# A change to a kernel

A Trainium2 kernel in raw Bass. Each change is traced through the code before it is run; then its result is given, and at the end why.

## The inputs

From the reference program:

~~~python
kernel_name = 'mk_gnn_resnorm_d2_gnn_r8_7e9587'
~~~

The reference program's inputs, by name, type and shape:

~~~text
x: float32 [12500, 96]
src: int32 [212500]
dst: int32 [212500]
edge_attr_96: float32 [212500, 96]
L0_gnn_W: float32 [96, 96]
L0_gnn_b: float32 [96]
L1_gnn_Wq: float32 [96, 96]
L1_gnn_bq: float32 [96]
L1_gnn_Wk: float32 [96, 96]
L1_gnn_bk: float32 [96]
L1_gnn_We: float32 [96, 96]
L1_gnn_be: float32 [96]
L1_gnn_Wv: float32 [96, 96]
L1_gnn_bv: float32 [96]
~~~

## The kernel

This version passes the check below. Parts that the changes do not touch are left out, as marked.

~~~python
from contextlib import ExitStack
import concourse.bass as bass
from concourse import mybir
from concourse.alu_op_type import AluOpType as ALU
FP32 = mybir.dt.float32
I32 = mybir.dt.int32
ACT = mybir.ActivationFunctionType
AX = mybir.AxisListType
DVE_ENGINE = mybir.EngineType.DVE
PE_ENGINE = mybir.EngineType.PE
POOL_ENGINE = mybir.EngineType.Pool
ACT_ENGINE = mybir.EngineType.Activation
SP_ENGINE = mybir.EngineType.SP
P = 128
NODES, EDGES, D, HEADS = 12500, 212500, 96, 8
HD = D // HEADS
NT = -(-NODES // P)
ET = -(-EDGES // P)
G = 4
NG = -(-ET // G)
TAIL_ROWS = -(-(EDGES - (ET - 1) * P) // 32) * 32
WIN = 64
CT = 4
CN = CT * P
FULL = -(-NT // CT) - 1
NC = FULL + min(2, NT - FULL * CT)
PER = -(-(CN * EDGES) // (NODES * G * P))
LAG = 4
RINGC = 4
RN = RINGC * CN
SW = RN + WIN
SLOTS = RINGC * CT
W0 = 2 * D
R0 = 8
R1 = 6
RO = 4
RE = 4
QA = 3
PACE = 3
XP = 7
XN = NT // XP
HV = HD + 1
W1 = HEADS * HV
KV = D + W1
TINY = 1e-37
LIMIT = 64.0
EPS_MSG, EPS_LN, EPS_Z, CLIP = 1e-7, 1e-5, 1e-6, 5.0
def tiles_of_group(g):
    return min(G, ET - g * G)
def first_tile(c):
    return c * CT if c <= FULL else NT - 1
def tiles_of_chunk(c):
    return min(CT, (NT if c == NC - 1 else NT - 1) - c * CT) if c <= FULL else 1
def last_group(c):
    if c < FULL:
        return min(PER * (c + 1) + (LAG if c < FULL - 1 else 0), NG - 1)
    return NG - 1 if c == NC - 1 else (NT - 1) * EDGES // (NODES * G)
WIDE = {"turn": 1, "copy": 2, "out": 3, "stats": 4, "root": 4, "norm": 6, "turn_x1": 7, "copy_x1": 7, "project": 8,
        "evict": 8, "turn1": 2, "quot1": 2, "stats1": 3, "norm1": 5, "root1": 5}
NEAR = {"turn": 0, "copy": 0, "out": 1, "stats": 2, "root": 1, "norm": 3, "turn_x1": 3, "copy_x1": 2, "project": 3,
        "evict": 3, "turn1": 1, "quot1": 1, "stats1": 2, "norm1": 3, "root1": 3}
def wraps(c):
    return 0 < c <= FULL and c % RINGC == 0
def stage(c, name):
    return last_group(c) + (WIDE if c < FULL - 1 else NEAR)[name]
def build(nc, x, src_pt, dst_pt, first, ids, edge_t, w0, wqkv, we, out):
    ctx = ExitStack()
    with ctx:
        def sb(name, shape, dt=FP32):
            return ctx.enter_context(nc.sbuf_tensor(name, shape, dt))
        def ps(name, shape, dt=FP32):
            return ctx.enter_context(nc.psum_tensor(name, shape, dt))
        def sem(name):
            return ctx.enter_context(nc.semaphore(name))
        query = nc.dram_tensor("query", (NT * P + P, D), FP32, kind="Internal").ap()
        key_value = nc.dram_tensor("key_value", (NT * P, KV), FP32, kind="Internal").ap()
        state0 = nc.dram_tensor("state0", (NT * P, 3 * D), FP32, kind="Internal").ap()
        state1 = nc.dram_tensor("state1", (NT * P, W1), FP32, kind="Internal").ap()
        projection = nc.dram_tensor("projection", (P, D), FP32, kind="Internal").ap()
        x1 = sb("x1", [P, NT, D])
        sums0 = sb("sums0", [P, SLOTS * W0])
        sums1 = sb("sums1", [W1, SW])
        rows = sb("rows", [P, R1, G, KV])
        src_i = sb("src_i", [P, NG * G], I32)
        rel = sb("rel", [P, NG, G])
        lane = sb("lane", [P, NG, G])
        base = sb("base", [P, NG], I32)
        slot = sb("slot", [1, NG], I32)
        halves = sb("halves", [1, NG, 2], I32)
        done_to = sb("done_to", [P, (NG // PER + 2) * PER], I32)
        ahead = sb("ahead", [P, NG])
        ex = sb("ex", [P, 2, G, 2 * D])
        onehot = sb("onehot", [P, RO, G, P])
        onehot_t = sb("onehot_t", [P, 2, 2, P])
        ea = sb("ea", [D + 1, RE, G, P])
        qw = sb("qw", [P, RE, 2 * D])
        prod = sb("prod", [P, 2, G, D])
        score = sb("score", [P, 2, G, HEADS])
        vals = sb("vals", [P, 2, G, W1])
        merged = sb("merged", [P, CT, D])
        mt = sb("mt", [D + 1, CN])
        x1t = sb("x1t", [D + 1, CN])
        qkv = sb("qkv", [P, 2, CT, D + KV])
        ys = sb("ys", [P, CT, D])
        outs = sb("outs", [P, 2, CT, D])
        bn = sb("bn", [P, CT, 6])
        mv = sb("mv", [P, CT, 2])
# ... lines 108 to 116 left out
        w0_sb = sb("w0_sb", [D + 1, D])
        wqkv_sb = sb("wqkv_sb", [D + 1, D + KV])
        we_sb = sb("we_sb", [D + 1, D])
        xmax = sb("xmax", [P, XP])
        both = sb("both", [P, 2])
        lim = sb("lim", [P, 4])
        top1 = sb("top1", [1, 4])
        gneg = sb("gneg", [P, 1])
        flag = sb("flag", [1, 1], I32)
        xr = rows[:, :, :, :].rearrange("p a b c -> p (a b c)")[:, 0:R0 * G * D].rearrange(
            "p (a b c) -> p a b c", b=G, c=D)
        dst_i = qkv[:, :, :, :].rearrange("p a b c -> p (a b c)")[:, 0:NG * G].bitcast(I32)
        line = qkv[0:1, :, :, :].rearrange("p a b c -> p (a b c)")
        e_ids = line[:, 0:2 * P].bitcast(I32)
        e_state, e_row, e_diff, e_query, e_proj, e_prod = (
            line[:, lo:hi] for lo, hi in ((3 * D, 6 * D), (6 * D, 6 * D + KV), (9 * D, 11 * D), (11 * D, 12 * D),
                                          (12 * D, 13 * D), (13 * D, 14 * D)))
        onehot1 = onehot[:, :, :, :].rearrange("p a b c -> p (a b c)")[:, 0:RO * G * WIN].rearrange(
            "p (a b c) -> p a b c", b=G, c=WIN)
        banks = ps("banks", [P, 8, 512])
        ps_sum0 = [banks[:, b, 0:W0] for b in range(2)]
        ps_lane = [banks[:, b, W0:W0 + P] for b in range(2)]
        ps_mt = banks[0:D, 2, :]
        ps_relu = [banks[:, 6 + b, 0:G * D].rearrange("p (a b) -> p a b", b=D) for b in range(2)]
        ps_y = banks[:, 2, 0:CT * D].rearrange("p (a b) -> p a b", b=D)
        ps_merged = banks[:, 3, 0:CT * D].rearrange("p (a b) -> p a b", b=D)
        ps_xt = banks[0:D, 3, :]
        ps_qkv = [banks[:, 4 + b, 0:D + KV] for b in range(2)]
        ps_misc = banks[:, 7, :]
        ps_e = [banks[:, b, 0:G * D] for b in range(2)]
        ps_q = [banks[:, 2 + b, 0:G * D] for b in range(2)]
        ps_t = banks[:, 4, 0:2 * P]
        ps_sum1 = [banks[0:W1, 5 + b, 0:WIN] for b in range(2)]
        ps_iota = [banks[:, 5 + b, WIN:2 * WIN] for b in range(2)]
        ps_exp = [banks[:, 5 + b, 2 * WIN:2 * WIN + G * HEADS].rearrange("p (a b) -> p a b", b=HEADS)
                  for b in range(2)]
        ps_z = banks[:, 7, 0:CT * W1].rearrange("p (a b) -> p a b", b=W1)
        s_src = [sem(f"s_src{b}") for b in range(2)]
        s_dst = sem("s_dst")
# ... lines 156 to 170 left out
        s_p = sem("s_p")
        s_oh = sem("s_oh")
        s_lane = sem("s_lane")
        s_sum = sem("s_sum")
        s_add = sem("s_add")
# ... lines 176 to 247 left out
        why = "first nodes of the groups are node numbers, and the ring's columns are below its length"
        def irregular(engine, kind):
            engine.wait_ge(s_flag, 1)
            return nc.values_load_multi_w_load_instructions(
                flag[0:1, 0:1], engines=[kind], min_val=0, max_val=1,
                skip_runtime_bounds_check_because="it is 0 or 1")[1][0]
        def group_values(kind, table, g, top):
            n = min(4, NG - g)
            return nc.values_load_multi_w_load_instructions(
                table[0:1, g:g + n], engines=[kind], min_val=0, max_val=top,
                skip_runtime_bounds_check_because=why)[1]
        def ring(c):
            return (first_tile(c) % SLOTS) * P
        def slots(c, n):
            lo = (first_tile(c) % SLOTS) * W0
            return sums0[:, lo:lo + n * W0].rearrange("p (k c) -> p k c", c=W0)
        block = ctx.enter_context(nc.Block())
        @block.sync
        def _(sp):
            def store_tables(c):
                b, n = c % 2, tiles_of_chunk(c)
                sp.wait_ge(s_ev, first_tile(c) + n)
                lo, hi = first_tile(c) * P, (first_tile(c) + n) * P
                sp.dma_start(key_value[lo:hi, :].rearrange("(k p) c -> p k c", p=P),
                             qkv[:, b, 0:n, D:D + KV]).then_inc(s_kvw[b], 16)
                sp.dma_start(query[lo:hi, :].rearrange("(k p) c -> p k c", p=P),
                             qkv[:, b, 0:n, 0:D]).then_inc(s_qrw[b], 16)
            def store_out(c):
                b, n = c % 2, tiles_of_chunk(c)
                sp.wait_ge(s_y2, c + 1)
                sp.dma_start(out[:, first_tile(c):first_tile(c) + n, :], outs[:, b, 0:n, :]).then_inc(s_out[b], 16)
            def tables_written():
                for b in range(2):
                    sp.wait_ge(s_kvw[b], 16 * ((NC + 1 - b) // 2))
                    sp.wait_ge(s_qrw[b], 16 * ((NC + 1 - b) // 2))
            sp.dma_start(src_i[:, 0:R0 * G], src_pt[:, 0:R0 * G]).then_inc(s_src[0], 16)
            sp.dma_start(dst_i[:, :], dst_pt).then_inc(s_dst, 16)
            sp.dma_start(base[:, :], first.to_broadcast([P, NG])).then_inc(s_dst, 16)
            sp.dma_start(src_i[:, R0 * G:NG * G], src_pt[:, R0 * G:NG * G]).then_inc(s_src[1], 16)
            for b in range(XP):
                sp.dma_start(x1[:, b * XN:(b + 1) * XN, :], x[b * XN * P:(b + 1) * XN * P, :].rearrange(
# ... lines 289 to 317 left out
            with sp.If(1 - irregular(sp, SP_ENGINE)):
                def load_edges(g):
                    r, n = g % RE, tiles_of_group(g)
                    if g >= RE:
                        sp.wait_ge(s_ee, g - RE + 1)
                    sp.dma_start(ea[0:D, r, 0:n, :], edge_t[g].rearrange("c (k e) -> c k e", e=P)[:, 0:n, :]
                                 ).then_inc(s_ea[r], 16)
                def load_queries(g, node):
                    r = g % RE
                    if g >= RE:
                        sp.wait_ge(s_qe, g - RE + 1)
                    for half in range(2):
                        sp.dma_start(qw[half * WIN:(half + 1) * WIN, r, half * D:(half + 1) * D],
                                     query[bass.ds(node, WIN), :]).then_inc(s_qw[r], 16)
                for g in range(RE):
                    load_edges(g)
# ... lines 334 to 352 left out
            with sp.If(irregular(sp, SP_ENGINE)):
                flat0 = state0.rearrange("(k p) c -> p k c", p=P)
                flat1 = state1.rearrange("(k p) c -> p k c", p=P)
                sp.dma_start(flat0, zeros[:, :].unsqueeze(1).to_broadcast([P, NT, 3 * D])).then_inc(s_prep, 16)
                sp.dma_start(flat1, zeros[:, 0:W1].unsqueeze(1).to_broadcast([P, NT, W1])).then_inc(s_prep, 16)
                sp.wait_ge(s_prep, 32)
                edge_by_edge([(e_row[:, 0:D], x, "src"), (e_state, state0, "dst")], s_eids, s_load, s_new,
# ... lines 360 to 368 left out
                def project(g, k):
                    sp.dma_start(ea[0:D, 0, 0, :], edge_t[bass.ds(g, 1)].rearrange("a c n -> (a c) n")
                                 [:, k * P:(k + 1) * P]).then_inc(s_tin1, 16)
                    sp.wait_ge(s_pcp, g * G + (k + 1))
                    sp.nop(nofuse=True)
                    sp.dma_start(projection, prod[:, 0, 0, :]).then_inc(s_pst, 16)
                    sp.wait_ge(s_pst, g * (16 * G) + 16 * (k + 1))
                    sp.nop(nofuse=True)
# ... lines 377 to 379 left out
                for c in range(NC):
# ... lines 381 to 383 left out
                    with nc.allow_non_contiguous_dma(reason="the ordered path turns its rows over"):
                        sp.dma_start(sums1[:, ring(c):ring(c) + n],
                                     state1[lo:lo + n, :].rearrange("n c -> c n")).then_inc(s_back1, 16)
                    store_out(c)
                sp.nop(nofuse=True)
# ... lines 389 to 391 left out
        def _(pool):
            pool.iota(iota_i[:, :], pattern=[[1, P]], base=0, channel_multiplier=0).then_inc(s_const, 1)
            pool.memset(ident[:, :], 1.0).then_inc(s_const, 1)
            pool.wait_ge(s_const, 2)
            pool.affine_select(out=ident[:, :], in_=ident[:, :], compare_op=ALU.is_equal, fill=0.0,
                               base=0, pattern=[[-1, P]], channel_multiplier=1).then_inc(s_const, 1)
            pool.iota(done_to[:, :], pattern=[[CN, NG // PER + 2], [0, PER]], base=-CN,
                      channel_multiplier=0).then_inc(s_const, 1)
            def gather_tile(g, u, r, to, table, s):
                n = TAIL_ROWS if g * G + u == ET - 1 else P
                pool.indirect_dma_start(
                    out=to[0:n, r, u, :], out_offset=None, in_=table,
                    in_offset=bass.IndirectOffsetOnAxis(ap=src_i[0:n, g * G + u:g * G + u + 1], axis=0)
                ).then_inc(s, 16)
            def gather(g, r, to, table, s):
                for u in range(tiles_of_group(g)):
                    gather_tile(g, u, r, to, table, s)
            pool.wait_ge(s_src[0], 16)
            for g in range(R0):
                gather(g, g, xr, x, s_row[g])
            pool.wait_ge(s_src[1], 16)
            with pool.If(1 - irregular(pool, POOL_ENGINE)):
                for g in range(R0, NG):
                    pool.wait_ge(s_sum, min(g - PACE, 2 * (g - R0)) + 1)
                    gather(g, g % R0, xr, x, s_row[g % R0])
                for b in range(2):
                    pool.wait_ge(s_kvw[b], 16 * ((NC + 1 - b) // 2))
                for g in range(NG):
                    if g < PACE:
                        gather(g, g % R1, rows, key_value, s_row1[g % R1])
                    else:
                        pool.wait_ge(s_sum1, g - PACE + 1)
                        gather_tile(g, 0, g % R1, rows, key_value, s_row1[g % R1])
                        marks = ((s_tr1, g - PACE + 3), (s_ee, g - PACE + 3), (s_qe, g - PACE + 3))
                        for u in range(1, tiles_of_group(g)):
                            s_mark, n_done = marks[u - 1]
                            pool.wait_ge(s_mark, n_done)
                            gather_tile(g, u, g % R1, rows, key_value, s_row1[g % R1])
                pool.nop(nofuse=True)
        @block.tensor
        def _(pe):
            pe.wait_ge(s_const, 4)
            pe.wait_ge(s_both, 2)
            for j in range(2):
                last = nc.tensor.transpose(ps_misc[0:1, j * P:(j + 1) * P], both[:, j:j + 1], ident[:, :])
            last.then_inc(s_flat, 1)
            pe.wait_ge(s_top, 1)
# ... lines 439 to 441 left out
            def turn_merged(c):
                pe.wait_ge(s_msg, c + 1)
                if c:
                    pe.wait_ge(s_yx, c)
                for u in range(tiles_of_chunk(c)):
                    last = nc.tensor.transpose(ps_mt[:, u * P:(u + 1) * P], merged[:, u, :], ident[:, :])
                last.then_inc(s_mtr, 1)
            def nodes_out(c):
                if c == 0:
                    pe.wait_ge(s_wi, 1)
                pe.wait_ge(s_mt, c + 1)
                for u in range(tiles_of_chunk(c)):
                    last = nc.tensor.matmul(ps_y[:, u, :], mt[:, u * P:(u + 1) * P], w0_sb[:, :], start=True, stop=True)
                last.then_inc(s_y, 1)
            def turn_nodes(c):
                pe.wait_ge(s_norm, c + 1)
                if c:
                    pe.wait_ge(s_x1t, c)
                for u in range(tiles_of_chunk(c)):
                    last = nc.tensor.transpose(ps_xt[:, u * P:(u + 1) * P], x1[:, first_tile(c) + u, :], ident[:, :])
                last.then_inc(s_xtr, 1)
            def project_nodes(c):
                pe.wait_ge(s_x1t, c + 1)
                for u in range(tiles_of_chunk(c)):
                    k = first_tile(c) + u
                    if k >= 2:
                        pe.wait_ge(s_ev, k - 1)
                    nc.tensor.matmul(ps_qkv[k % 2], x1t[:, u * P:(u + 1) * P], wqkv_sb[:, :],
                                     start=True, stop=True).then_inc(s_qkv, 1)
            def turn_sums(c, n_added):
                pe.wait_ge(s_add1, n_added)
                if wraps(c):
                    pe.wait_ge(s_fold1, c // RINGC)
                if c:
                    pe.wait_ge(s_quot, c)
                for u in range(tiles_of_chunk(c)):
                    lo = ring(c) + u * P
                    last = nc.tensor.transpose(ps_z[:, u, :], sums1[:, lo:lo + P], ident[0:W1, 0:W1])
                last.then_inc(s_z, 1)
            with pe.If(1 - irregular(pe, PE_ENGINE)):
                def sum_rows(g):
                    b, r, n = g % 2, g % RO, tiles_of_group(g)
                    pe.wait_ge(s_p, g + 1)
                    for u in range(n):
                        last = nc.tensor.matmul(ps_sum0[b], onehot[:, r, u, :], ex[:, b, u, :],
                                                start=u == 0, stop=u == n - 1)
                    last.then_inc(s_sum, 1)
                def node_stages(at):
                    for c in range(NC):
                        if stage(c, "turn") == at:
                            turn_merged(c)
                        if stage(c, "out") == at:
                            nodes_out(c)
                        if stage(c, "turn_x1") == at:
                            turn_nodes(c)
                        if stage(c, "project") == at:
                            project_nodes(c)
                for g in range(NG):
                    sum_rows(g)
                    node_stages(g - 1)
                for at in range(NG - 1, NG + 9):
                    node_stages(at)
                pe.wait_ge(s_add, NG)
                pe.wait_ge(s_norm, NC)
                pe.wait_ge(s_x1t, NC)
                pe.wait_ge(s_ev, NT)
                def edge_products(g):
                    b, r = g % 2, g % RE
                    pe.wait_ge(s_ea[r], 16 * (g // RE + 1))
                    for u in range(tiles_of_group(g)):
                        last = nc.tensor.matmul(ps_e[b][:, u * D:(u + 1) * D], ea[:, r, u, :], we_sb[:, :],
                                                start=True, stop=True)
                    last.then_inc(s_ee, 1)
                def query_rows(g):
                    b, r = g % 2, g % RE
                    pe.wait_ge(s_oht, g + 1)
                    pe.wait_ge(s_qw[r], 32 * (g // RE + 1))
                    for j in range(2):
                        last = nc.tensor.matmul(ps_q[b][:, 2 * j * D:2 * (j + 1) * D], onehot_t[:, b, j, :],
                                                qw[:, r, :], start=True, stop=True)
                    last.then_inc(s_qe, 1)
                def turn_onehot(g):
                    if g < 2:
                        pe.wait_ge(s_oh1, g + 1)
                    if g == 1:
                        pe.wait_ge(s_oht, g)
                    for j in range(2):
                        last = nc.tensor.transpose(
                            ps_t[:, j * P:(j + 1) * P],
                            onehot1[:, g % RO, 2 * j:2 * j + 2, :].rearrange("p a b -> p (a b)"), ident[:, :])
                    last.then_inc(s_tr1, 1)
                def sum_values(g):
                    b, n = g % 2, tiles_of_group(g)
                    pe.wait_ge(s_vals, g + 1)
                    for u in range(n):
                        last = nc.tensor.matmul(ps_sum1[b], vals[:, b, u, :], onehot1[:, g % RO, u, :],
                                                start=u == 0, stop=u == n - 1)
                    last.then_inc(s_sum1, 1)
# ... lines 540 to 572 left out
        def _(act):
            def copy_merged(c):
                n = tiles_of_chunk(c) * P
                act.wait_ge(s_mtr, c + 1)
                if c:
                    act.wait_ge(s_y, c)
                nc.scalar.copy(mt[0:D, 0:n], ps_mt[:, 0:n]).then_inc(s_mt, 1)
            def root(c):
                n = tiles_of_chunk(c)
                act.wait_ge(s_var, c + 1)
                if c:
                    act.wait_ge(s_norm, c)
                nc.scalar.activation(std[:, 0:n], inv[:, 0:n], ACT.Sqrt).then_inc(s_std, 1)
            def copy_turned(c):
                n = tiles_of_chunk(c) * P
                act.wait_ge(s_xtr, c + 1)
                if c:
                    act.wait_ge(s_qkv, first_tile(c))
                nc.scalar.copy(x1t[0:D, 0:n], ps_xt[:, 0:n]).then_inc(s_x1t, 1)
            def copy_projected(c, n):
                if c >= 2:
                    act.wait_ge(s_kvw[c % 2], 16 * (c // 2))
                    act.wait_ge(s_qrw[c % 2], 16 * (c // 2))
                for u in range(n):
                    k = first_tile(c) + u
                    act.wait_ge(s_qkv, k + 1)
                    nc.scalar.copy(qkv[:, c % 2, u, :], ps_qkv[k % 2]).then_inc(s_ev, 1)
            def root1(c):
                n = tiles_of_chunk(c)
                act.wait_ge(s_var1, c + 1)
                nc.scalar.activation(std[:, 0:n], inv[:, 0:n], ACT.Sqrt).then_inc(s_std1, 1)
            act.wait_ge(s_init, 1)
            nc.scalar.activation(warm[:, :], zeros[0:1, 0:1], ACT.Exp)
            with act.If(1 - irregular(act, ACT_ENGINE)):
                def relu_rows(g):
                    b, r, n = g % 2, g % R0, tiles_of_group(g)
                    act.wait_ge(s_row[r], 16 * G * (g // R0) + 16 * n)
                    if g >= 2:
                        act.wait_ge(s_sum, g - 1)
                    nc.scalar.activation(ps_relu[b][:, 0:n, :], xr[:, r, 0:n, :], ACT.Relu).then_inc(s_relu, 1)
                def exp_rows(g):
                    b, n = g % 2, tiles_of_group(g)
                    act.wait_ge(s_relu, g + 1)
                    nc.scalar.activation(ex[:, b, 0:n, 0:D], ps_relu[b][:, 0:n, :], ACT.Exp,
                                         bias=gneg[:, :]).then_inc(s_exp, 1)
                def node_stages(at):
                    for c in range(NC):
                        if stage(c, "copy") == at:
                            copy_merged(c)
                        if stage(c, "root") == at:
                            root(c)
                        if stage(c, "copy_x1") == at:
                            copy_turned(c)
                        if stage(c, "evict") == at:
                            copy_projected(c, tiles_of_chunk(c) - (c == NC - 1))
                act.wait_ge(s_gneg, 1)
                for g in range(NG):
                    relu_rows(g)
                    exp_rows(g)
                    node_stages(g - 2)
                for at in range(NG - 2, NG + 9):
                    node_stages(at)
                def copy_onehot(g):
                    act.wait_ge(s_tr1, g + 1)
                    nc.scalar.copy(onehot_t[:, g % 2, :, :].rearrange("p a b -> p (a b)"), ps_t).then_inc(s_oht, 1)
                def exp_scores(g):
                    b, n = g % 2, tiles_of_group(g)
                    act.wait_ge(s_clip, g + 1)
                    nc.scalar.activation(ps_exp[b][:, 0:n, :], score[:, b, 0:n, :], ACT.Exp).then_inc(s_exp1, 1)
                copy_onehot(0)
                copy_onehot(1)
                for g in range(NG):
                    exp_scores(g)
                    if g + 2 < NG:
                        copy_onehot(g + 2)
                    for c in range(NC):
# ... lines 649 to 654 left out
            with act.If(irregular(act, ACT_ENGINE)):
                with act.Fori(0, NG * G * P) as n:
                    act.wait_ge(s_diff, n + 1)
                    nc.scalar.activation(e_diff, e_diff, ACT.Exp).then_inc(s_eexp, 1)
                for c in range(NC):
                    copy_merged(c)
# ... lines 661 to 663 left out
                with act.Fori(0, NG * G) as t:
                    act.wait_ge(s_proj, t + 1)
                    nc.scalar.copy(prod[:, 0, 0, :], ps_e[0][:, 0:D]).then_inc(s_pcp, 1)
                    with act.Fori(0, P) as u:
                        act.wait_ge(s_clip1, t * P + u + 1)
                        nc.scalar.activation(e_prod[:, 0:HEADS], e_prod[:, 0:HEADS], ACT.Exp).then_inc(s_eexp1, 1)
                for c in range(NC):
                    root1(c)
                act.nop(nofuse=True)
        @block.vector
        def _(dve):
            chain = [0]
            def link(ins):
                chain[0] += 1
                ins.then_inc(s_dve, 1)
                dve.wait_ge(s_dve, chain[0])
            V = nc.vector
# ... lines 681 to 689 left out
            V.memset(both[:, :], 0.0)
            V.memset(onehot[:, :, :, :], 0.0).then_inc(s_init, 1)
            every = sums0[:, :].rearrange("p (k c) -> p k c", c=W0)
            V.memset(every[:, :, 0:D], TINY)
            V.memset(every[:, :, D:W0], 0.0).then_inc(s_zero, 1)
            V.memset(sums1[:, :], 0.0).then_inc(s_zero1, 1)
            dve.wait_ge(s_const, 4)
# ... lines 697 to 712 left out
            V.tensor_copy(lane[:, :, :], lane[:, :, :].bitcast(I32))
            V.tensor_scalar(halves[:, :, 1], base[0:1, :], 7, SLOTS - 1, ALU.arith_shift_right, ALU.bitwise_and)
            link(V.tensor_scalar(halves[:, :, 0], halves[:, :, 0], 7, SLOTS - 1, ALU.arith_shift_right,
                                 ALU.bitwise_and))
            V.tensor_scalar(halves[:, :, :], halves[:, :, :], W0, None, ALU.mult)
            V.tensor_reduce(lim[:, 0:1], rel[:, :, :], AX.XY, ALU.max)
            V.tensor_reduce(lim[:, 1:2], rel[:, :, :], AX.XY, ALU.min)
            V.tensor_reduce(lim[:, 2:3], ahead[:, :], AX.X, ALU.max)
            link(V.tensor_reduce(lim[:, 3:4], ahead[:, :], AX.X, ALU.min))
            V.tensor_scalar(lim[:, 0:1], lim[:, 0:1], float(WIN - 1), None, ALU.is_gt)
            V.tensor_scalar(lim[:, 1:2], lim[:, 1:2], 0.0, None, ALU.is_lt)
            V.tensor_scalar(lim[:, 2:3], lim[:, 2:3], float(RN - WIN - CN), None, ALU.is_gt)
            link(V.tensor_scalar(lim[:, 3:4], lim[:, 3:4], 0.0, None, ALU.is_lt))
            dve.wait_ge(s_init, 1)
            V.tensor_reduce(both[:, 1:2], lim[:, :], AX.X, ALU.max).then_inc(s_both, 1)
            def make_onehot0(g):
                n = tiles_of_group(g)
                V.tensor_tensor(onehot[:, g % RO, 0:n, :], ps_lane[(g + 1) % 2].unsqueeze(1).to_broadcast([P, n, P]),
                                lane[:, g, 0:n].unsqueeze(2).to_broadcast([P, n, P]), ALU.is_equal).then_inc(s_oh, 1)
            def make_onehot1(g):
                n = tiles_of_group(g)
                V.tensor_tensor(onehot1[:, g % RO, 0:n, :], ps_iota[g % 2].unsqueeze(1).to_broadcast([P, n, WIN]),
                                rel[:, g, 0:n].unsqueeze(2).to_broadcast([P, n, WIN]), ALU.is_equal).then_inc(s_oh1, 1)
            for b in range(XP):
                dve.wait_ge(s_x[b], 16)
                last = V.tensor_reduce(xmax[:, b:b + 1], x1[:, b * XN:(b + 1) * XN, :], AX.XY, ALU.max)
            link(last)
            V.tensor_reduce(both[:, 0:1], xmax[:, :], AX.X, ALU.max).then_inc(s_both, 1)
            dve.wait_ge(s_flat, 1)
            link(V.tensor_reduce(top1[:, 0:2], ps_misc[0:1, 0:2 * P].rearrange("p (a b) -> p a b", b=P), AX.X, ALU.max))
            V.tensor_scalar(top1[:, 2:3], top1[:, 0:1], 0.0, -1.0, ALU.max, ALU.mult).then_inc(s_top, 1)
            link(V.tensor_scalar(top1[:, 3:4], top1[:, 0:1], LIMIT, None, ALU.is_gt))
            V.tensor_tensor(flag[:, :], top1[:, 3:4], top1[:, 1:2], ALU.max).then_inc(s_flag, 1)
            dve.wait_ge(s_spread, 1)
            V.tensor_copy(gneg[:, :], ps_misc[:, 2 * P:2 * P + 1]).then_inc(s_gneg, 1)
            def scale_weights():
                dve.wait_ge(s_w, 64)
                V.tensor_scalar(wqkv_sb[:, 0:D], wqkv_sb[:, 0:D], float(HD) ** -0.5, None, ALU.mult).then_inc(s_wi, 1)
            def messages(c):
                n = tiles_of_chunk(c)
# ... lines 753 to 759 left out
                dve.wait_ge(s_ma, 2 * c + 1)
                V.tensor_tensor(held, held, weighted, ALU.mult).then_inc(s_ma, 1)
                dve.wait_ge(s_ma, 2 * c + 2)
                V.tensor_tensor(to, held, x1[:, first_tile(c):first_tile(c) + n, :], ALU.add).then_inc(s_msg, 1)
                if first_tile(c) + SLOTS < NT:
                    V.memset(total, TINY)
                    V.memset(weighted, 0.0).then_inc(s_zero, 1)
            def node_stats(c):
                n = tiles_of_chunk(c)
                dve.wait_ge(s_y, c + 1)
                if c:
                    dve.wait_ge(s_norm, c)
                V.tensor_tensor(ys[:, 0:n, :], ps_y[:, 0:n, :], x1[:, first_tile(c):first_tile(c) + n, :], ALU.add).then_inc(s_yx, 1)
                dve.wait_ge(s_yx, c + 1)
                for u in range(n):
# ... lines 775 to 780 left out
                dve.wait_ge(s_ag, c + 1)
                V.tensor_scalar(inv[:, 0:n], mv[:, 0:n, 1], EPS_LN, None, ALU.add).then_inc(s_ve, 1)
                dve.wait_ge(s_ve, c + 1)
                V.reciprocal(inv[:, 0:n], inv[:, 0:n]).then_inc(s_var, 1)
            def node_norm(c):
                dve.wait_ge(s_std, c + 1)
                for u in range(tiles_of_chunk(c)):
                    last = V.tensor_scalar(x1[:, first_tile(c) + u, :], ys[:, u, :], mv[:, u, 0:1], std[:, u:u + 1],
                                           ALU.subtract, ALU.mult)
                last.then_inc(s_norm, 1)
            def quotients(c):
# ... lines 792 to 796 left out
                z = ps_z[:, 0:n, :].rearrange("p k (h e) -> p k h e", e=HV)
                V.tensor_scalar(zr[:, 0:n, :], z[:, :, :, HD], EPS_Z, None, ALU.add).then_inc(s_zr, 1)
                dve.wait_ge(s_zr, 2 * c + 1)
                V.reciprocal(zr[:, 0:n, :], zr[:, 0:n, :]).then_inc(s_zr, 1)
                dve.wait_ge(s_zr, 2 * c + 2)
                V.tensor_tensor(ys[:, 0:n, :].rearrange("p k (h d) -> p k h d", d=HD),
                                z[:, :, :, 0:HD],
                                zr[:, 0:n, :].unsqueeze(3).to_broadcast([P, n, HEADS, HD]), ALU.mult).then_inc(s_quot, 1)
                dve.wait_ge(s_quot, c + 1)
                V.tensor_tensor(ys[:, 0:n, :], ys[:, 0:n, :], x1[:, first_tile(c):first_tile(c) + n, :], ALU.add).then_inc(s_res, 1)
            def out_stats(c):
                n = tiles_of_chunk(c)
# ... lines 809 to 816 left out
                dve.wait_ge(s_ag1, c + 1)
                V.tensor_scalar(inv[:, 0:n], mv[:, 0:n, 1], EPS_LN, None, ALU.add).then_inc(s_ve1, 1)
                dve.wait_ge(s_ve1, c + 1)
                V.reciprocal(inv[:, 0:n], inv[:, 0:n]).then_inc(s_var1, 1)
            def out_norm(c):
                dve.wait_ge(s_std1, c + 1)
                if c >= 2:
                    dve.wait_ge(s_out[c % 2], 16 * (c // 2))
                for u in range(tiles_of_chunk(c)):
                    last = V.tensor_scalar(outs[:, c % 2, u, :], ys[:, u, :], mv[:, u, 0:1], std[:, u:u + 1],
                                           ALU.subtract, ALU.mult)
                last.then_inc(s_y2, 1)
            with dve.If(1 - irregular(dve, DVE_ENGINE)):
                def weigh_rows(g):
                    b, n = g % 2, tiles_of_group(g)
                    dve.wait_ge(s_exp, g + 1)
                    V.scalar_tensor_tensor(out=ex[:, b, 0:n, D:2 * D], in0=ps_relu[b][:, 0:n, :], scalar=EPS_MSG,
                                           in1=ex[:, b, 0:n, 0:D], op0=ALU.add, op1=ALU.mult).then_inc(s_p, 1)
                def add_rows(g, low, high):
                    dve.wait_ge(s_sum, g + 1)
                    if g:
                        dve.wait_ge(s_add, g)
                    else:
                        dve.wait_ge(s_zero, 1)
                    acc = sums0[0:WIN, bass.ds(low, W0)]
                    V.tensor_tensor(acc, acc, ps_sum0[g % 2][0:WIN, :], ALU.add)
                    acc = sums0[WIN:P, bass.ds(high, W0)]
                    V.tensor_tensor(acc, acc, ps_sum0[g % 2][WIN:P, :], ALU.add).then_inc(s_add, 1)
                def copy_projected_end():
                    c, u, k = NC - 1, tiles_of_chunk(NC - 1) - 1, NT - 1
                    if c >= 2:
                        dve.wait_ge(s_kvw[c % 2], 16 * (c // 2))
                        dve.wait_ge(s_qrw[c % 2], 16 * (c // 2))
                    dve.wait_ge(s_qkv, k + 1)
                    V.tensor_copy(qkv[:, c % 2, u, :], ps_qkv[k % 2]).then_inc(s_ev, 1)
                def node_stages(at):
                    for c in range(NC):
                        if last_group(c) == at:
                            dve.wait_ge(s_add, at + 1)
                            messages(c)
                        if stage(c, "stats") == at:
                            node_stats(c)
                        if stage(c, "norm") == at:
                            node_norm(c)
                for b in range(2):
                    V.tensor_copy(ps_lane[b], iota_w[:, :]).then_inc(s_lane, 1)
                dve.wait_ge(s_lane, 2)
                make_onehot0(0)
                make_onehot0(1)
                for g in range(NG + 1):
                    if g < NG:
                        weigh_rows(g)
                    if g == R0:
                        scale_weights()
                    if g:
                        if (g - 1) % 2 == 0:
                            m = 2 * min(2, NG - g + 1)
                            ats = nc.values_load_multi_w_load_instructions(
                                halves[0:1, g - 1:g - 1 + m // 2, :].rearrange("p a b -> p (a b)"),
                                engines=[DVE_ENGINE], min_val=0, max_val=(SLOTS - 1) * W0,
                                skip_runtime_bounds_check_because=why)[1]
                        k = 2 * ((g - 1) % 2)
                        add_rows(g - 1, ats[k], ats[k + 1])
                    if g + 2 < NG:
                        make_onehot0(g + 2)
                    if g:
                        node_stages(g - 1)
                for at in range(NG, NG + 7):
                    node_stages(at)
                copy_projected_end()
                def key_products(g):
                    b, r, n = g % 2, g % R1, tiles_of_group(g)
                    dve.wait_ge(s_row1[r], 16 * G * (g // R1) + 16 * n)
                    dve.wait_ge(s_qe, g + 1)
                    V.tensor_tensor(prod[:, b, 0:n, :], rows[:, r, 0:n, 0:D],
                                    ps_q[b][:, 0:n * D].rearrange("p (a b) -> p a b", b=D), ALU.mult).then_inc(s_pk, 1)
                def weigh_values(g):
                    b, r, n = g % 2, g % R1, tiles_of_group(g)
                    dve.wait_ge(s_exp1, g + 1)
                    V.tensor_tensor(vals[:, b, 0:n, :].rearrange("p a (h e) -> p a h e", e=HV),
                                    rows[:, r, 0:n, D:KV].rearrange("p a (h e) -> p a h e", e=HV),
                                    ps_exp[b][:, 0:n, :].unsqueeze(3).to_broadcast([P, n, HEADS, HV]),
                                    ALU.mult).then_inc(s_vals, 1)
                def edge_scores(g):
                    b, n = g % 2, tiles_of_group(g)
                    dve.wait_ge(s_pk, g + 1)
                    V.tensor_tensor(prod[:, b, 0:n, :], prod[:, b, 0:n, :],
                                    ps_e[b][:, 0:n * D].rearrange("p (a b) -> p a b", b=D), ALU.mult).then_inc(s_pe, 1)
                def add_values(g, at):
                    dve.wait_ge(s_sum1, g + 1)
                    if g:
                        dve.wait_ge(s_add1, g)
                    else:
                        dve.wait_ge(s_zero1, 1)
                    acc = sums1[:, bass.ds(at, WIN)]
                    V.tensor_tensor(acc, acc, ps_sum1[g % 2], ALU.add).then_inc(s_add1, 1)
                def head_sums(g):
                    b, n = g % 2, tiles_of_group(g)
                    dve.wait_ge(s_pe, g + 1)
                    V.tensor_reduce(score[:, b, 0:n, :], prod[:, b, 0:n, :].rearrange("p a (h d) -> p a h d", d=HD),
                                    AX.X, ALU.add).then_inc(s_red, 1)
                def clip_scores(g):
                    b, n = g % 2, tiles_of_group(g)
                    dve.wait_ge(s_red, g + 1)
                    V.tensor_scalar(score[:, b, 0:n, :], score[:, b, 0:n, :], -CLIP, CLIP, ALU.max,
                                    ALU.min).then_inc(s_clip, 1)
                def fold_ring1(c):
                    dve.wait_ge(s_add1, last_group(c) + 1)
                    link(V.tensor_tensor(sums1[:, 0:WIN], sums1[:, 0:WIN], sums1[:, RN:SW], ALU.add))
                    V.memset(sums1[:, RN:SW], 0.0).then_inc(s_fold1, 1)
                def out_stages(at):
                    for c in range(NC):
                        if last_group(c) == at and wraps(c):
                            fold_ring1(c)
                        if stage(c, "quot1") == at:
                            quotients(c)
                        if stage(c, "stats1") == at:
                            out_stats(c)
                        if stage(c, "norm1") == at:
                            out_norm(c)
                dve.wait_ge(s_sum, NG)
                dve.wait_ge(s_norm, NC)
                dve.wait_ge(s_ev, NT)
                for b in range(2):
                    V.tensor_copy(ps_iota[b], iota_w[:, 0:WIN]).then_inc(s_iota, 1)
                dve.wait_ge(s_iota, 2)
                make_onehot1(0)
# ... lines 944 to 962 left out
            with dve.If(irregular(dve, DVE_ENGINE)):
# ... lines 964 to 966 left out
                with dve.Fori(0, NG * G * P) as n:
                    dve.wait_ge(s_load, n * 32 + 32)
                    V.tensor_scalar(m, m, 0.0, EPS_MSG, ALU.max, ALU.add).then_inc(s_one, 1)
                    dve.wait_ge(s_one, n * 5 + 1)
                    V.tensor_tensor(e_prod, top, m, ALU.max).then_inc(s_one, 1)
# ... lines 972 to 978 left out
                    V.tensor_tensor(weighted, weighted, e_diff[:, 0:D], ALU.mult)
                    V.tensor_tensor(m, m, e_diff[:, D:2 * D], ALU.mult).then_inc(s_one, 1)
                    dve.wait_ge(s_one, n * 5 + 4)
                    V.tensor_tensor(weight, weight, e_diff[:, D:2 * D], ALU.add).then_inc(s_one, 1)
                    V.tensor_tensor(weighted, weighted, m, ALU.add).then_inc(s_new, 1)
                    dve.wait_ge(s_one, n * 5 + 5)
                for c in range(NC):
# ... lines 986 to 994 left out
                with dve.Fori(0, NG * G * P) as n:
                    dve.wait_ge(s_load1, n * 64 + 64)
                    V.tensor_tensor(e_query, e_query, e_row[:, 0:D], ALU.mult).then_inc(s_one1, 1)
                    dve.wait_ge(s_one1, n * 4 + 1)
                    V.tensor_tensor(e_query, e_query, e_proj, ALU.mult).then_inc(s_one1, 1)
                    dve.wait_ge(s_one1, n * 4 + 2)
                    V.tensor_reduce(e_score, e_query.rearrange("p (h d) -> p h d", d=HD), AX.X, ALU.add).then_inc(s_one1, 1)
                    dve.wait_ge(s_one1, n * 4 + 3)
                    V.tensor_scalar(e_score, e_score, -CLIP, CLIP, ALU.max, ALU.min).then_inc(s_clip1, 1)
                    dve.wait_ge(s_eexp1, n + 1)
                    V.tensor_tensor(e_row[:, D:KV].rearrange("p (h e) -> p h e", e=HV),
                                    e_row[:, D:KV].rearrange("p (h e) -> p h e", e=HV),
                                    e_score.unsqueeze(2).to_broadcast([1, HEADS, HV]), ALU.mult).then_inc(s_one1, 1)
                    dve.wait_ge(s_one1, n * 4 + 4)
                    V.tensor_tensor(e_state[:, 0:W1], e_state[:, 0:W1], e_row[:, D:KV], ALU.add).then_inc(s_new1, 1)
                for c in range(NC):
                    if wraps(c):
# ... lines 1012 to 1016 left out
def kernel(x, src, dst, edge_attr_96, L0_gnn_W, L0_gnn_b, L1_gnn_Wq, L1_gnn_bq, L1_gnn_Wk, L1_gnn_bk,
# ... lines 1018 to 1042 left out
    aps = [nc.dram_tensor(k, v.shape, mybir.dt.from_np(v.dtype), kind="ExternalInput").ap()
           for k, v in arrays.items()]
    out = nc.dram_tensor("out", (P, NT, D), FP32, kind="ExternalOutput").ap()
# ... lines 1046 to 1049 left out
~~~

## The check

Each version is built for the chip and then run in the instruction-level simulator with its race detector on. The run must end, and the outputs must be finite and agree with the reference within bounds. A version can fail by a data race, a semaphore race, a deadlock, NaN or inf, wrong values, a read of memory that it has not written, or a refusal by the build. The simulator fills memory that was never written with NaN and refuses most reads of bytes that still belong to an earlier tile. The race detector takes semaphore waits and drains, with what follows from them, as order. Queue order serves between TensorE's matmuls and transposes, except in the row-tile case below; on another engine it does not order a compute instruction's write after an earlier compute instruction's read, whatever the distance. It also counts as data races, when nothing orders them, two engines on one PSUM bank and 32-partition quadrant, reads included; two matmuls from different row tiles of one tiling mode into one bank and quadrant; and two Pool instructions in which different Q7 cores both read or both write the same 16 partitions, the cores being counted from each operand's start partition. A wait on an engine's compute instruction covers its earlier compute instructions. Most reads of SBUF or PSUM bytes last written under another tensor's name are refused, padding included.

## Change 1, to the kernel above

~~~diff
--- before.py
+++ after.py
@@ -37,6 +37,9 @@
 RE = 4
 QA = 3
 PACE = 3
+RX = 4
+BACK = 3
+PACE0 = 5
 XP = 7
 XN = NT // XP
 HV = HD + 1
@@ -89,7 +92,7 @@
         halves = sb("halves", [1, NG, 2], I32)
         done_to = sb("done_to", [P, (NG // PER + 2) * PER], I32)
         ahead = sb("ahead", [P, NG])
-        ex = sb("ex", [P, 2, G, 2 * D])
+        ex = sb("ex", [P, RX, G, 2 * D])
         onehot = sb("onehot", [P, RO, G, P])
         onehot_t = sb("onehot_t", [P, 2, 2, P])
         ea = sb("ea", [D + 1, RE, G, P])
@@ -134,7 +137,7 @@
         onehot1 = onehot[:, :, :, :].rearrange("p a b c -> p (a b c)")[:, 0:RO * G * WIN].rearrange(
             "p (a b c) -> p a b c", b=G, c=WIN)
         banks = ps("banks", [P, 8, 512])
-        ps_sum0 = [banks[:, b, 0:W0] for b in range(2)]
+        ps_sum0 = [banks[:, b, lo:lo + W0] for b, lo in ((0, 0), (1, 0), (4, D + KV), (5, D + KV))]
         ps_lane = [banks[:, b, W0:W0 + P] for b in range(2)]
         ps_mt = banks[0:D, 2, :]
         ps_relu = [banks[:, 6 + b, 0:G * D].rearrange("p (a b) -> p a b", b=D) for b in range(2)]
@@ -412,7 +415,7 @@
             pool.wait_ge(s_src[1], 16)
             with pool.If(1 - irregular(pool, POOL_ENGINE)):
                 for g in range(R0, NG):
-                    pool.wait_ge(s_sum, min(g - PACE, 2 * (g - R0)) + 1)
+                    pool.wait_ge(s_sum, min(g - PACE0, 2 * (g - R0)) + 1)
                     gather(g, g % R0, xr, x, s_row[g % R0])
                 for b in range(2):
                     pool.wait_ge(s_kvw[b], 16 * ((NC + 1 - b) // 2))
@@ -480,7 +483,7 @@
                 last.then_inc(s_z, 1)
             with pe.If(1 - irregular(pe, PE_ENGINE)):
                 def sum_rows(g):
-                    b, r, n = g % 2, g % RO, tiles_of_group(g)
+                    b, r, n = g % RX, g % RO, tiles_of_group(g)
                     pe.wait_ge(s_p, g + 1)
                     for u in range(n):
                         last = nc.tensor.matmul(ps_sum0[b], onehot[:, r, u, :], ex[:, b, u, :],
@@ -498,8 +501,8 @@
                             project_nodes(c)
                 for g in range(NG):
                     sum_rows(g)
-                    node_stages(g - 1)
-                for at in range(NG - 1, NG + 9):
+                    node_stages(g - BACK)
+                for at in range(NG - BACK, NG + 9):
                     node_stages(at)
                 pe.wait_ge(s_add, NG)
                 pe.wait_ge(s_norm, NC)
@@ -608,12 +611,14 @@
                     b, r, n = g % 2, g % R0, tiles_of_group(g)
                     act.wait_ge(s_row[r], 16 * G * (g // R0) + 16 * n)
                     if g >= 2:
-                        act.wait_ge(s_sum, g - 1)
+                        act.wait_ge(s_p, g - 1)
                     nc.scalar.activation(ps_relu[b][:, 0:n, :], xr[:, r, 0:n, :], ACT.Relu).then_inc(s_relu, 1)
                 def exp_rows(g):
                     b, n = g % 2, tiles_of_group(g)
                     act.wait_ge(s_relu, g + 1)
-                    nc.scalar.activation(ex[:, b, 0:n, 0:D], ps_relu[b][:, 0:n, :], ACT.Exp,
+                    if g >= RX:
+                        act.wait_ge(s_sum, g - RX + 1)
+                    nc.scalar.activation(ex[:, g % RX, 0:n, 0:D], ps_relu[b][:, 0:n, :], ACT.Exp,
                                          bias=gneg[:, :]).then_inc(s_exp, 1)
                 def node_stages(at):
                     for c in range(NC):
@@ -629,8 +634,8 @@
                 for g in range(NG):
                     relu_rows(g)
                     exp_rows(g)
-                    node_stages(g - 2)
-                for at in range(NG - 2, NG + 9):
+                    node_stages(g - BACK - 1)
+                for at in range(NG - BACK - 1, NG + 9):
                     node_stages(at)
                 def copy_onehot(g):
                     act.wait_ge(s_tr1, g + 1)
@@ -727,7 +732,7 @@
             V.tensor_reduce(both[:, 1:2], lim[:, :], AX.X, ALU.max).then_inc(s_both, 1)
             def make_onehot0(g):
                 n = tiles_of_group(g)
-                V.tensor_tensor(onehot[:, g % RO, 0:n, :], ps_lane[(g + 1) % 2].unsqueeze(1).to_broadcast([P, n, P]),
+                V.tensor_tensor(onehot[:, g % RO, 0:n, :], ps_lane[int(g % RX == 1)].unsqueeze(1).to_broadcast([P, n, P]),
                                 lane[:, g, 0:n].unsqueeze(2).to_broadcast([P, n, P]), ALU.is_equal).then_inc(s_oh, 1)
             def make_onehot1(g):
                 n = tiles_of_group(g)
@@ -830,8 +835,8 @@
                 def weigh_rows(g):
                     b, n = g % 2, tiles_of_group(g)
                     dve.wait_ge(s_exp, g + 1)
-                    V.scalar_tensor_tensor(out=ex[:, b, 0:n, D:2 * D], in0=ps_relu[b][:, 0:n, :], scalar=EPS_MSG,
-                                           in1=ex[:, b, 0:n, 0:D], op0=ALU.add, op1=ALU.mult).then_inc(s_p, 1)
+                    V.scalar_tensor_tensor(out=ex[:, g % RX, 0:n, D:2 * D], in0=ps_relu[b][:, 0:n, :], scalar=EPS_MSG,
+                                           in1=ex[:, g % RX, 0:n, 0:D], op0=ALU.add, op1=ALU.mult).then_inc(s_p, 1)
                 def add_rows(g, low, high):
                     dve.wait_ge(s_sum, g + 1)
                     if g:
@@ -839,9 +844,9 @@
                     else:
                         dve.wait_ge(s_zero, 1)
                     acc = sums0[0:WIN, bass.ds(low, W0)]
-                    V.tensor_tensor(acc, acc, ps_sum0[g % 2][0:WIN, :], ALU.add)
+                    V.tensor_tensor(acc, acc, ps_sum0[g % RX][0:WIN, :], ALU.add)
                     acc = sums0[WIN:P, bass.ds(high, W0)]
-                    V.tensor_tensor(acc, acc, ps_sum0[g % 2][WIN:P, :], ALU.add).then_inc(s_add, 1)
+                    V.tensor_tensor(acc, acc, ps_sum0[g % RX][WIN:P, :], ALU.add).then_inc(s_add, 1)
                 def copy_projected_end():
                     c, u, k = NC - 1, tiles_of_chunk(NC - 1) - 1, NT - 1
                     if c >= 2:
@@ -862,25 +867,25 @@
                     V.tensor_copy(ps_lane[b], iota_w[:, :]).then_inc(s_lane, 1)
                 dve.wait_ge(s_lane, 2)
                 make_onehot0(0)
-                make_onehot0(1)
-                for g in range(NG + 1):
+                for g in range(NG + BACK):
                     if g < NG:
                         weigh_rows(g)
                     if g == R0:
                         scale_weights()
-                    if g:
-                        if (g - 1) % 2 == 0:
-                            m = 2 * min(2, NG - g + 1)
+                    h = g - BACK
+                    if h >= 0:
+                        if h % 2 == 0:
+                            m = min(2, NG - h)
                             ats = nc.values_load_multi_w_load_instructions(
-                                halves[0:1, g - 1:g - 1 + m // 2, :].rearrange("p a b -> p (a b)"),
+                                halves[0:1, h:h + m, :].rearrange("p a b -> p (a b)"),
                                 engines=[DVE_ENGINE], min_val=0, max_val=(SLOTS - 1) * W0,
                                 skip_runtime_bounds_check_because=why)[1]
-                        k = 2 * ((g - 1) % 2)
-                        add_rows(g - 1, ats[k], ats[k + 1])
-                    if g + 2 < NG:
-                        make_onehot0(g + 2)
-                    if g:
-                        node_stages(g - 1)
+                        k = 2 * (h % 2)
+                        add_rows(h, ats[k], ats[k + 1])
+                    if g + 1 < NG:
+                        make_onehot0(g + 1)
+                    if h >= 0:
+                        node_stages(h)
                 for at in range(NG, NG + 7):
                     node_stages(at)
                 copy_projected_end()
~~~

### Trace

1. The hunks, in diff order.
   - Constants RX = 4, BACK = 3, PACE0 = 5 are added.
   - `ex` goes from 2 to 4 slots of [G, 2*D].
   - `ps_sum0` becomes four views: banks 0 and 1 at column 0, banks 4 and 5 at column 296.
   - The Pool gather's wait on `s_sum` uses PACE0.
   - `sum_rows` indexes `ex` and `ps_sum0` by g % 4.
   - PE node stages run at g - 3.
   - `relu_rows` waits on `s_p` in place of `s_sum`.
   - `exp_rows` gains a wait on `s_sum` and writes `ex[g % 4]`.
   - ACT node stages run at g - 4.
   - `make_onehot0` reads `ps_lane[int(g % RX == 1)]`.
   - `weigh_rows` and `add_rows` index by g % 4.
   - The DVE loop adds group h = g - 3, makes one-hot g + 1, and regroups the `halves` loads.

2. Space. `ex` grows by 2*4*192*4 = 6144 bytes per partition. The large printed tensors come to about 170 KB (x1 37632, rows 19200, sums0 12288, ex 12288 and so on), against about 208 KiB usable. In PSUM, 296 + 192 = 488 columns, inside the 512 of a bank. Each matmul output stays in one bank, so this fits.

3. Is an `ex` slot rewritten too early? `exp_rows(g)` waits for `s_sum` >= g - 3, so `sum_rows(g-4)` has finished: g = 4 waits for 1, g = 415 waits for 412. `weigh_rows(g)` waits `s_exp` >= g + 1 and so follows. The `ex` ring closes.

4. `ps_relu` and `xr`. `relu_rows(g)` waits `s_p` >= g - 1, which is `weigh_rows(g-2)`, the last reader of bank 6 + g%2. The Pool gather for g = 8 waits 1, for g = 9 waits min(4, 2) + 1 = 3, and for g = 100 waits 96. Slot g % 8 was read by `relu_rows(g-8)`, which precedes `sum_rows(g-8)` through `s_exp` and `s_p`. Those counts are enough.

5. Reuse of a sum bank. `sum_rows(g)` writes the view of group g - 4. It waits `s_p` >= g + 1. On DVE `add_rows(g-4)` is in iteration g - 1, ahead of `weigh_rows(g)`, and a wait on an engine's compute instruction covers its earlier compute instructions. This is ordered too.

6. `onehot` slots. `sum_rows(g)` reads slot g % 4, made in DVE iteration g - 1 before `weigh_rows(g)`, so `s_p` covers it. `make_onehot0(g+1)` rewrites the slot of g - 3 after `add_rows(g-3)` has waited `s_sum` >= g - 2. For g = 0, 1, 2 the slots 1, 2, 3 have no earlier group. SBUF is ordered.

7. Loads, bounds and deadlock. Here NG = 416. h = 0 loads four values; h = 414 loads m = 2 groups, and h = 415 uses k = 2. The loop ends at g = 418 with h = 415. PE stages continue from 413, ACT stages from 412, DVE stages from 416, with none skipped. For the `s_sum` waits, DVE at g = 3 needs `sum_rows(0)`, which needs only `s_p` = 1. ACT at g = 4 needs the same one. No cycle appears.

8. Which bank does the one-hot maker share with PE? `ps_lane[0]` is bank 0, columns 192 to 319, and `ps_lane[1]` is bank 1. PE writes bank 0 over all 128 partitions when g % 4 == 0 and bank 1 when g % 4 == 1. At `make_onehot0(g+1)` DVE knows through `add_rows(g-3)` that sums up to g - 3 are finished. Already released by `s_p` are sums g - 2, g - 1 and g.
   - One-hot 1 (iteration 0): the released sum is 0, in bank 0; the read is of bank 1. Disjoint.
   - One-hot 2 (iteration 1): the index is int(2 == 1) = 0, so DVE reads bank 0. `weigh_rows(0)` has raised `s_p` to 1, so `sum_rows(0)` may be writing bank 0.
   - One-hot 4 (iteration 3): sums 1, 2, 3 are open in banks 1, 4, 5; the read is of bank 0. Disjoint.

9. Does another wait order one-hot 2 after `sum_rows(0)`? DVE's waits in between are only `s_exp` >= 2 in `weigh_rows(1)`; h = -2 gives no `add_rows`. ACT's `relu_rows(1)` has no `s_p` wait and `exp_rows(1)` has no `s_sum` wait, since g < RX. So nothing carries `s_sum` to DVE. The reverse order is absent as well: `sum_rows(0)` waits only for `s_p` >= 1, which precedes the read. A TensorE write and a VectorE read in one bank and in the same quadrants are unordered. The Trainium skill's page "PSUM — Partial Sum Buffer" says disjoint columns in one bank and quadrant still collide, so the column gap between 0:192 and 192:320 does not help.

10. A middle trip, g = 5. One-hot 6 reads bank 0; `add_rows(2)` has waited `s_sum` >= 3, and `exp_rows(5)` carried `s_sum` >= 2. `sum_rows(4)`, writing bank 0, needs `s_sum` >= 5 to be known finished. It is open again. One-hot 3 and one-hot 7 have the same gap against sums 0 and 4.

11. Banks 4 and 5 against `ps_qkv`. Chunk 1 has last group 38 and its evict at 46, hence ACT iteration 50, after `exp_rows(50)`. DVE may then finish `weigh_rows(50)`, and PE may run `sum_rows(50)`, where 50 % 4 = 2 is bank 4. ACT meanwhile copies `ps_qkv[k % 2]` from banks 4 and 5. Nothing orders the two. Chunk 0 projects in PE iteration 32, while DVE's `add_rows(30)` in iteration 33 may read bank 4 with no wait on `s_qkv`. These are further bank conflicts. The accumulation itself is safe: PE finishes each group of four matmuls before any projection with `start=True`.

12. The bodies of `messages`, `node_stats`, `out_stats`, `quotients`, `edge_by_edge` and `kernel` are partly left out; the conflict at group 1 comes before any node stage and does not depend on them.

13. Weighing. Values, the rings in SBUF, space and progress all hold. The earliest fault is DVE's read of bank 0 for one-hot 2 against PE's `sum_rows(0)`, missing an order on every schedule; the bank 4 and 5 conflicts come later. The forecast is a data race by PSUM bank conflict.

Verdict before the run: it fails with a data race (chance of passing: 4 in 100).

### Result

The version failed with a data race.

~~~text
PsumBankConflict: PSUM bank conflict (core 0): DVE READ(banks) and the earlier PE WRITE(banks) both use PSUM bank 0, partitions 0-31, and nothing orders them: the earlier instruction is PE instruction #7 and engine DVE is only synchronized with PE instructions through #3.
Prior Instruction I-17806 :  PE Matmult out=[dt.float32@banks_set:[[4096, 128], [1, 192]]] in=[dt.float32@ex_set+576:[[3072, 128], [1, 192]], dt.float32@onehot_set+384:[[2048, 128], [1, 128]]] start_tensor_calc=False stop_tensor_calc=True tile_size=(128, 128) tile_position=(0, 0)  update:S[s_sum]++1
Current Instruction I-33541 : DVE TensorTensor out=[dt.float32@onehot_set+1024:[[2048, 128], [1, 512]]] in=[dt.float32@banks_set+192:[[4096, 128], [0, 4], [1, 128]], dt.float32@lane_set+8:[[1664, 128], [1, 4], [0, 128]]] op=AluOpType.is_equal  update:S[s_oh]++1
~~~

## Trying a fix

Steps 8 and 9 found this: `make_onehot0(2)`, DVE I-33541, reads bank 0 from column 192 while PE I-17806, `sum_rows(0)`, writes columns 0 to 191. The repair takes lanes off the sum banks and, by step 11, keeps projections off banks 4 and 5.

~~~diff
--- before.py
+++ after.py
@@ -145,5 +145,5 @@
         ps_merged = banks[:, 3, 0:CT * D].rearrange("p (a b) -> p a b", b=D)
         ps_xt = banks[0:D, 3, :]
-        ps_qkv = [banks[:, 4 + b, 0:D + KV] for b in range(2)]
+        ps_qkv = [banks[:, 2 + b, 0:D + KV] for b in range(2)]
         ps_misc = banks[:, 7, :]
         ps_e = [banks[:, b, 0:G * D] for b in range(2)]
@@ -733,5 +733,5 @@
             def make_onehot0(g):
                 n = tiles_of_group(g)
-                V.tensor_tensor(onehot[:, g % RO, 0:n, :], ps_lane[int(g % RX == 1)].unsqueeze(1).to_broadcast([P, n, P]),
+                V.tensor_tensor(onehot[:, g % RO, 0:n, :], iota_w[:, :].unsqueeze(1).to_broadcast([P, n, P]),
                                 lane[:, g, 0:n].unsqueeze(2).to_broadcast([P, n, P]), ALU.is_equal).then_inc(s_oh, 1)
             def make_onehot1(g):
@@ -756,4 +756,6 @@
             def messages(c):
                 n = tiles_of_chunk(c)
+                if c:
+                    dve.wait_ge(s_ev, first_tile(c))
                 total, weighted = slots(c, n)[:, :, 0:D], slots(c, n)[:, :, D:W0]
                 to = merged[:, 0:n, :]
~~~

One-hots read SBUF, and the four sum banks serve only sums during that phase. Banks 2 and 3 take the projections: `s_norm` and `s_x1t` order the same chunk's earlier uses, and the new `s_ev` wait orders the next chunk's. Counts 96 and 97 are reachable at chunks 24 and 25, because evictions precede in stage order without needing the later messages. Left-out lines of `messages` and the definition of `iota_w` remain the risk; space is unchanged. Chance of passing: 85 in 100.

The patched version passed the check.

The pass confirms the forecast: the patch cures the fault and keeps four slots, four sum banks and BACK = 3. It was not run on a chip. It gives up overlap: `messages(c)` now waits for earlier evictions. "serve only sums during that phase" is false: `V.tensor_copy(ps_lane[b], iota_w[:, :])` still writes banks 0 and 1 before the first sum. No one-hot reads those copies now. No hunk was tested alone.

## Why change 1 failed

The deciding rule comes from the check and the skill's PSUM page: two engines are kept apart by bank and quadrant, so disjoint columns need an order too.

Before the change, `ps_lane[(g + 1) % 2]` was read in iteration g - 2. From group 3 on, `add_rows(g - 3)` had just finished that bank's last sum, and its next one was not yet released. In that phase banks 4 and 5 held no sums.

By the skill page a real overlap on the chip raises `PSUM_COLLISION` and can return wrong reads; whether these two overlap in time was not run.

The trace in hindsight. Steps 8 and 9 decided it. The later conflicts in steps 10 and 11 are real by the printed code, but the run stopped before it could show them. The patched version has neither: its one-hots read `iota_w`, and its projections leave banks 4 and 5 to the sums. Its pass also bears out the four-slot `ex` ring, BACK = 3 and the PACE0 gather wait under the checker. The fault at group 1's iteration rested on no left-out line. That banks 2 and 3 could take the projections did rest partly on the left-out body of `messages`, and the pass bears it out.

To carry over. When a lag between producing and consuming PSUM sums is lengthened, list for every other user of those banks, reader or writer, which matmuls are already released but not yet waited for, starting with the first trips, where the consumer's wait does not exist yet. Disjoint columns of one bank do not separate two engines.
